# A change to a kernel

A Trainium2 kernel in Tile for eight cores. Each change is traced through the code before it is run; then its result is given, and at the end why.

## The inputs

From the reference program:

~~~python
kernel_name = 'mk_xattn_seq_d1_seqx_r2_40f633'
~~~

The reference program's inputs, by name, type and shape, before any split over the cores:

~~~text
x: bfloat16 [2, 2048, 640]
ctx_2048: bfloat16 [2, 154, 1024]
fside_S_0: bfloat16 [2048]
L0_xattn_W_q: bfloat16 [640, 640]
L0_xattn_W_k: bfloat16 [1024, 640]
L0_xattn_W_v: bfloat16 [1024, 640]
L0_xattn_W_k_ip: bfloat16 [1024, 640]
L0_xattn_W_v_ip: bfloat16 [1024, 640]
L0_xattn_W_out: bfloat16 [640, 640]
L0_xattn_b_out: bfloat16 [640]
~~~

## The kernel

This version passes the check below.

~~~python
from concourse import mybir
import concourse.bass as bass
from concourse.libnrt import PhysicalAddress, get_dma_mask_from_physical, logical_to_physical_core_id
F32 = mybir.dt.float32
BF = mybir.dt.bfloat16
AF = mybir.ActivationFunctionType
ALU = mybir.AluOpType
AX = mybir.AxisListType
ET = mybir.EngineType
EPS2 = 1e-24
LNS = 2.0 ** 20
SCALE = 32 ** -0.5
ZMIN, ZMAX = 1e-6, 1e15
RNMAX = (EPS2 * LNS) ** -0.5
GROUPS = [list(range(8))]
QUARTER = ("core_b", "hbm")
def input_shard_spec():
    return {
        "x": ("core_a", QUARTER, None),
        "ctx_2048": ("core_a", None, None),
        "fside_S_0": (QUARTER,),
        "L0_xattn_W_k": (None, QUARTER),
        "L0_xattn_W_v": (None, QUARTER),
        "L0_xattn_W_k_ip": (None, QUARTER),
        "L0_xattn_W_v_ip": (None, QUARTER),
    }
def _phys(arm, rank):
    base = arm.logical - arm.logical % 8
    return logical_to_physical_core_id(base + rank, arm.node_id_4, trn_type="TRN2")
def kernel(tc, ins, outs):
    nc = tc.nc
    out = outs[0]
    x = ins["x"].rearrange("b s c -> (b s) c").rearrange("(p k) c -> p k c", k=4)
    ctx = ins["ctx_2048"].rearrange("b t e -> (b t) e")
    out_t = out.rearrange("b s c -> (b s) c").rearrange("(r p k) c -> p r k c", p=128, k=4)
    with (
        tc.sbuf_pool(name="const", bufs=1) as cp,
        tc.sbuf_pool(name="work", bufs=2) as wp,
        tc.sbuf_pool(name="prod", bufs=8) as ep,
        tc.sbuf_pool(name="exact", bufs=1) as fp,
        tc.psum_pool(name="psc", bufs=2) as psc,
        tc.psum_pool(name="pgm", bufs=2) as pgm,
        tc.psum_pool(name="pgl", bufs=1) as pgl,
        tc.psum_pool(name="pvz", bufs=1) as pvz,
        tc.psum_pool(name="pmi", bufs=1) as pmi,
        tc.manual_schedule(engines={ET.PE, ET.Activation, ET.DVE, ET.Pool, ET.SP}),
    ):
        def ct(shape, dt, name):
            return cp.tile(shape, dt, name=name)
        V, A, T, P = nc.vector, nc.scalar, nc.tensor, nc.gpsimd
        ctxm = ct([128, 1024], BF, "ctxm")
        ctxl = ct([26, 1024], BF, "ctxl")
        wk, wv, wki, wvi = (ct([128, 8, 160], BF, n) for n in ("wk", "wv", "wki", "wvi"))
        wq = ct([128, 5, 640], BF, "wq")
        wout = ct([128, 5, 640], BF, "wout")
        xs = ct([128, 4, 640], BF, "xs")
        mask = ct([128, 4], BF, "mask")
        nc.sync.dma_start(out=ctxm[:], in_=ctx[0:128, :])
        nc.scalar.dma_start(out=ctxl[:], in_=ctx[128:154, :])
        for t, n in ((wk, "L0_xattn_W_k"), (wv, "L0_xattn_W_v"), (wki, "L0_xattn_W_k_ip"), (wvi, "L0_xattn_W_v_ip")):
            nc.sync.dma_start(out=t[:], in_=ins[n].rearrange("(p k) c -> p k c", k=8))
        nc.sync.dma_start(out=xs[:], in_=x)
        wq_t = ins["L0_xattn_W_q"].rearrange("(p k) c -> p k c", k=5)
        nc.sync.dma_start(out=wq[:, :, 0:256], in_=wq_t[:, :, 0:256])
        nc.sync.dma_start(out=wq[:, :, 256:640], in_=wq_t[:, :, 256:640])
        nc.sync.dma_start(out=mask[:], in_=ins["fside_S_0"].rearrange("(p k) -> p k", k=4))
        warm = ct([128, 512], BF, "warm")
        V.memset(warm[:], 0.0)
        ident = ct([128, 128], BF, "ident")
        P.memset(ident[:], 0.0)
        P.affine_select(out=ident[:], in_=ident[:], compare_op=ALU.not_equal, fill=1.0,
                        base=0, pattern=[[-1, 128]], channel_multiplier=1)
        ones = ct([128, 1], BF, "ones")
        kbd = ct([128, 5, 128], BF, "kbd")
        kip = ct([128, 5, 16], BF, "kip")
        vipt = ct([128, 480], BF, "vipt")
        gbd = ct([128, 128], BF, "gbd")
        bdv = ct([128, 5, 148], BF, "bdv")
        g2ml = ct([128, 32], BF, "g2ml")
        bdone = ct([128, 4], BF, "bdone")
        vmm = ct([128, 20, 37], BF, "vmm")
        V.memset(ones[:], 1.0)
        ipn = ct([68, 160], BF, "ipn")
        esel = ct([68, 8], BF, "esel")
        V.tensor_copy(esel[:, 0:4], ident[0:68, 64:68])
        V.tensor_copy(esel[:, 4:8], ident[0:68, 32:36])
        for t in (kbd, kip, vipt, gbd, g2ml, bdone, ipn):
            V.memset(t[:], 0.0)
        zsel = ct([128, 4], BF, "zsel")
        V.tensor_copy(zsel[:], ident[:, 22:128:32])
        for j in range(4):
            V.memset(bdone[32 * j:32 * j + 22, j:j + 1], 1.0)
            V.memset(gbd[32 * j:32 * j + 22, 32 * j + 22:32 * j + 23], 1.0)
        V.memset(g2ml[:, 22:23], 1.0)
        P.memset(bdv[:], 0.0)
        P.memset(vmm[:, :, 36:37], 1.0)
        for j in range(4):
            P.memset(bdv[32 * j:32 * j + 22, :, 37 * j + 36:37 * j + 37], 1.0)
        A.preload_act_table_set("natural_log_exp_and_others")
        pw = psc.tile([128, 512], F32, name="sc")
        for _ in range(8):
            T.matmul(pw[:], lhsT=warm[:, 0:128], rhs=warm[:], start=True, stop=True)
        junk = ct([26, 1024], BF, "junk")
        ssq = ct([26, 1], F32, "ssq")
        A.activation(junk[:], ctxl[:], AF.Square, accum_out=ssq[:])
        V.tensor_scalar(ssq[:], ssq[:], EPS2, None, ALU.max)
        rip = ct([26, 1], F32, "rip")
        A.activation(rip[:], ssq[:], AF.Ln, scale=LNS)
        A.activation(rip[:], rip[:], AF.Exp, scale=-0.5)
        rsel = ct([26, 4], BF, "rsel")
        V.tensor_scalar(rsel[:], ident[0:26, 22:26], rip[:], LNS ** 0.5, ALU.mult, ALU.mult)
        one26 = ct([26, 128], BF, "one26")
        V.memset(one26[:], 1.0)
        sel = ct([22, 4, 32], BF, "sel")
        V.memset(sel[:], 0.0)
        V.tensor_copy(sel[:, :, 0:22], ident[0:22, 0:22].unsqueeze(1).to_broadcast([22, 4, 22]))
        ctxT = ct([128, 8, 154], BF, "ctxT")
        for hf in range(4):
            pt = (psc if hf % 2 else pgm).tile([128, 2, 154], BF, name="sc" if hf % 2 else "gm")
            for k2 in range(2):
                k = hf * 2 + k2
                T.transpose(pt[:, k2, 0:128], ctxm[:, k::8], ident[:])
                T.transpose(pt[:, k2, 128:154], ctxl[:, k::8], ident[0:26, 0:26])
            (A.copy if hf in (1, 2) else V.tensor_copy)(ctxT[:, 2 * hf:2 * hf + 2, :], pt[:])
        kA = ct([128, 158], BF, "kA")
        kB = ct([32, 158], BF, "kB")
        vms = ct([128, 160], BF, "vms")
        vls = ct([22, 160], BF, "vls")
        pk = pvz.tile([128, 158], F32, name="vza")
        for k in range(8):
            T.matmul(pk[:, 0:150], lhsT=wk[:, k, 0:128], rhs=ctxT[:, k, 0:150], start=k == 0, stop=k == 7)
        pv = psc.tile([128, 160], F32, name="sc")
        for k in range(8):
            T.matmul(pv[:], lhsT=ctxT[:, k, 0:128], rhs=wv[:, k, :], start=k == 0, stop=k == 7)
        A.copy(vms[:], pv[:])
        p4 = pvz.tile([128, 160], F32, name="vzb")
        for k in range(8):
            for c0, w, lhsT, rhs in ((0, 22, ctxT[:, k, 128:150], wv[:, k, :]), (32, 4, ctxT[:, k, 150:154], wvi[:, k, :]),
                                     (64, 4, ctxT[:, k, 150:154], wki[:, k, :]), (96, 32, wk[:, k, 128:160], ctxT[:, k, 0:150])):
                T.matmul(p4[c0:c0 + w, 0:rhs.shape[-1]], lhsT=lhsT, rhs=rhs, start=k == 0, stop=k == 7, skip_group_check=True,
                         tile_position=(0, c0))
        V.tensor_copy(ipn[64:68, :], p4[64:68, :])
        V.tensor_copy(ipn[32:36, :], p4[32:36, :])
        V.tensor_copy(vls[:], p4[0:22, :])
        V.tensor_copy(kB[:, 0:150], p4[96:128, 0:150])
        pgx = pgm.tile([22, 26], F32, name="gm")
        for k in range(8):
            T.matmul(pgx[:], lhsT=ctxT[:, k, 128:150], rhs=ctxT[:, k, 128:154], start=k == 0, stop=k == 7)
        prip = pmi.tile([128, 4], F32, name="mi")
        T.matmul(prip[:], lhsT=one26[:], rhs=rsel[:], start=True, stop=True)
        pg = pgm.tile([128, 154], F32, name="gm")
        for k in range(8):
            T.matmul(pg[:], lhsT=ctxT[:, k, 0:128], rhs=ctxT[:, k, 0:154], start=k == 0, stop=k == 7)
        pi = pgl.tile([32, 8], F32, name="gl")
        T.matmul(pk[:, 150:158], lhsT=ipn[:, 0:128], rhs=esel[:], start=True, stop=True)
        T.matmul(pi[:], lhsT=ipn[:, 128:160], rhs=esel[:], start=True, stop=True)
        V.tensor_copy(kA[:], pk[:])
        V.tensor_copy(kB[:, 150:158], pi[:])
        kT = ct([128, 5, 158], BF, "kT")
        vm4 = ct([128, 640], BF, "vm4")
        vl4 = ct([22, 640], BF, "vl4")
        recv = [ct([128, 8, 640], BF, f"recv{i}") for i in range(4)]
        mine = [ct([128, 640], BF, f"mine{i}") for i in range(4)]
        with tc.collective(replica_groups=GROUPS, shared_outs=[kT[:], vm4[:], vl4[:], *[r[:] for r in recv]], sems=7) as cc:
            for arm in tc.SwitchCoreId([ET.Pool]):
                r = arm.logical % 8
                b, q = r // 4, r % 4
                me = _phys(arm, r)
                taken = 0
                transfers = []
                for q2 in range(4):
                    to = _phys(arm, b * 4 + q2)
                    pa = PhysicalAddress.from_phys(to, node_id=arm.node_id_4)
                    free = get_dma_mask_from_physical(me, to) & ~taken
                    es = [e for e in range(16) if free >> e & 1][:4]
                    assert len(es) == 4
                    m = sum(1 << e for e in es)
                    taken |= m
                    def D(ap):
                        return bass.Dst(ap, rid=pa.rid, pnc=pa.pnc, write_sem=cc.sems[4].sem)
                    pieces = [([vms[:]], [D(vm4[:, 160 * q:160 * q + 160])]),
                              ([vls[:]], [D(vl4[:, 160 * q:160 * q + 160])])]
                    for n in range(5):
                        g, j = divmod(5 * q + n, 4)
                        src = kA[32 * n:32 * n + 32, :] if n < 4 else kB[:]
                        pieces.append(([src], [D(kT[32 * j:32 * j + 32, g, :])]))
                    transfers.append(bass.RemoteDMATransfer(dma_engine_mask=m, pieces=pieces))
                cc.remote_dma_fused(transfers)
            P.memset(wout[0:1, 0, 0:1], 0.0)
            nc.sync.dma_start(out=wout[:], in_=ins["L0_xattn_W_out"].rearrange("(g p) c -> p g c", g=5))
            us = ct([81, 640], BF, "us")
            nc.sync.dma_start(out=us[80:81, :], in_=ins["L0_xattn_b_out"][:].unsqueeze(0))
            cc.wait_inc(cc.sems[4], 16, acquire=[kT[:], vm4[:], vl4[:]])
            xT = ct([128, 5, 512], BF, "xT")
            def xtr(k):
                pool, name = ((psc, "sc"), (psc, "sc"), (pvz, "vza"), (pvz, "vzb"), (pmi, "mi"))[k]
                pt = pool.tile([128, 512], BF, name=name)
                for st in range(4):
                    T.transpose(pt[:, st * 128:(st + 1) * 128], xs[:, st, k::5], ident[:])
                (V.tensor_copy if k % 2 == 0 else A.copy)(xT[:, k, :], pt[:])
            xtr(0)
            gls = ct([22, 26], BF, "gls")
            V.tensor_copy(gls[:], pgx[:])
            xtr(1)
            ripb = ct([128, 4], F32, "ripb")
            V.tensor_copy(ripb[:], prip[:])
            xtr(2)
            gmm = ct([128, 128], BF, "gmm")
            V.tensor_scalar(g2ml[:, 0:22], pg[:, 128:150], 2.0, None, ALU.mult)
            V.tensor_copy(gmm[:], pg[:, 0:128])
            V.tensor_tensor(vmm[:, :, 32:36], pg[:, 150:154].unsqueeze(1).to_broadcast([128, 20, 4]), ripb[:].unsqueeze(1).to_broadcast([128, 20, 4]), ALU.mult)
            xtr(3)
            pr = pgl.tile([128, 26], F32, name="gl")
            T.matmul(pr[:], lhsT=sel[:].rearrange("p a b -> p (a b)"), rhs=gls[:], start=True, stop=True)
            xtr(4)
            qT = ct([128, 5, 512], BF, "qT")
            def qproj(g):
                pq = (pgm if g == 0 else pmi).tile([128, 512], F32, name="gm" if g == 0 else "mi")
                for k in range(5):
                    T.matmul(pq[:], lhsT=wq[:, k, 128 * g:128 * g + 128], rhs=xT[:, k, :], start=k == 0, stop=k == 4)
                V.tensor_copy(qT[:, g, :], pq[:])
            qproj(0)
            for j in range(4):
                R = slice(32 * j, 32 * j + 32)
                P.tensor_copy(kbd[R, :, 32 * j:32 * j + 22], kT[R, :, 128:150])
            P.tensor_copy(vmm[:, :, 0:32], vm4[:].rearrange("p (h d) -> p h d", d=32))
            vlv = vl4[:].rearrange("p (g j d) -> p g j d", j=4, d=32)
            for j in range(4):
                R = slice(32 * j, 32 * j + 32)
                P.tensor_copy(bdv[32 * j:32 * j + 22, :, 37 * j:37 * j + 32], vlv[:, :, j, :])
            for j in range(4):
                R = slice(32 * j, 32 * j + 32)
                P.tensor_copy(kip[R, :, 4 * j:4 * j + 4], kT[R, :, 150:154])
            for j in range(4):
                R = slice(32 * j, 32 * j + 32)
                P.tensor_copy(vipt[R].rearrange("p (g c) -> p g c", c=96)[:, :, 4 * j:4 * j + 4], kT[R, :, 154:158])
            maskf = ct([128, 4], F32, "maskf")
            P.tensor_copy(maskf[:], mask[:])
            pipt = [ct([128, 81], BF, f"pip{n}") for n in range(2)]
            for t in pipt:
                P.memset(t[:, 80:81], 1.0)
            def build_us(hf):
                C = slice(320 * hf, 320 * hf + 320)
                pu = (psc if hf else pmi).tile([80, 320], F32, name="sc" if hf else "mi")
                for g in range(5):
                    T.matmul(pu[:], lhsT=vipt[:, 80 * g:80 * g + 80], rhs=wout[:, g, C], start=g == 0, stop=g == 4)
                V.tensor_copy(us[0:80, C], pu[:])
            em = [ct([128, 4, 512], BF, f"em{g}") for g in range(5)]
            eL = ct([128, 5, 512], BF, "eL")
            pL = ct([128, 5, 512], BF, "pL")
            pd0 = [ct([128, 4, 128], BF, f"pd0_{g}") for g in range(5)]
            gb0 = {g: ct([128, 4, 128], BF, f"gb0_{g}") for g in (0, 2)}
            rows = lambda i: slice(128 * i, 128 * i + 128)
            flat = lambda t: t.rearrange("p a b -> p (a b)")
            st_ = [dict() for _ in range(4)]
            def scores(g):
                ts = [pool.tile([128, 512], F32, name=name) for pool, name in ((psc, "sc"), (psc, "sc"), (pvz, "vza"), (pvz, "vzb"))]
                for j, t in enumerate(ts):
                    R = slice(32 * j, 32 * j + 32)
                    T.matmul(t[:], lhsT=kT[R, g, 0:128], rhs=qT[R, g, :], start=True, stop=True)
                for j, t in enumerate(ts):
                    A.activation(em[g][:, j, :], t[:], AF.Exp, scale=SCALE)
            def scores_left(g):
                t = pgm.tile([128, 512], F32, name="gm")
                T.matmul(t[:], lhsT=kbd[:, g, :], rhs=qT[:, g, :], start=True, stop=True)
                A.activation(eL[:, g, :], t[:], AF.Exp, scale=SCALE)
            def gram_left(g):
                gl = pgl.tile([128, 512], F32, name="gl")
                for j in range(4):
                    T.matmul(gl[32 * j:32 * j + 32, :], lhsT=g2ml[:], rhs=em[g][:, j, :], start=True, stop=False, skip_group_check=True)
                T.matmul(gl[:], lhsT=gbd[:], rhs=eL[:, g, :], start=False, stop=True, skip_group_check=True)
                V.tensor_tensor(pL[:, g, :], gl[:], eL[:, g, :], ALU.mult)
            def vz_of(i, g):
                S = st_[i]
                return (S["vza"], g) if g < 3 else (S["vzb"], g - 3)
            def gram_main(i, g, later=False):
                e = em[g][:, :, rows(i)]
                gm = pgm.tile([128, 4, 128], F32, name="gm")
                T.matmul(gm[:], lhsT=gmm[:], rhs=e, start=True, stop=True)
                st_[i]["pd", g] = pd = pd0[g] if i == 0 else ep.tile([128, 4, 128], BF, name="pd")
                if g in (0, 2):
                    gb = gb0[g] if i == 0 else ep.tile([128, 4, 128], BF, name="gb")
                    A.copy(gb[:], gm[:])
                    mult = lambda: P.tensor_tensor(pd[:], gb[:], e, ALU.mult)
                else:
                    mult = lambda: V.tensor_tensor(pd[:], gm[:], e, ALU.mult)
                if later:
                    return mult
                mult()
            def values(i, g):
                S = st_[i]
                if g == 0 and "vza" not in S:
                    S["vza"] = pvz.tile([128, 492], F32, name="vza")
                if g == 3 and "vzb" not in S:
                    S["vzb"] = pvz.tile([128, 428], F32, name="vzb")
                vz, gg = vz_of(i, g)
                ao = 444 if g < 3 else 296
                v = vz[:, 148 * gg:148 * gg + 148]
                T.matmul(v, lhsT=eL[:, g, rows(i)], rhs=bdv[:, g, :], start=gg == 0, stop=False, skip_group_check=True)
                for j in range(4):
                    T.matmul(v[:, 37 * j:37 * j + 37], lhsT=em[g][:, j, rows(i)], rhs=vmm[:, 4 * g + j, :], start=False, stop=True, skip_group_check=True)
                T.matmul(vz[:, ao + 16 * gg:ao + 16 * gg + 16], lhsT=qT[:, g, rows(i)], rhs=kip[:, g, :], start=False, stop=True, skip_group_check=True)
            def s_main(i, g):
                S = st_[i]
                if g == 0:
                    S["S"] = psc.tile([128, 20], F32, name="sc")
                pd = S["pd", g]
                for j in range(4):
                    c = 4 * g + j
                    T.matmul(S["S"][:, c:c + 1], lhsT=pd[:, j, :], rhs=ones[:], start=c == 0, stop=False, skip_group_check=True)
            def s_left(i):
                for g in range(5):
                    T.matmul(st_[i]["S"][:, 4 * g:4 * g + 4], lhsT=pL[:, g, rows(i)], rhs=bdone[:], start=False, stop=True, skip_group_check=True)
            okb = ct([128, 80], BF, "okb")
            def zsums(zs, g):
                for i in range(4):
                    c = 16 * g + 4 * i
                    T.matmul(zs[:, c:c + 4], lhsT=pL[:, g, rows(i)], rhs=zsel[:], start=c == 0, stop=True, skip_group_check=True)
            def zcheck(zs, c0, c1):
                zc = zs[:, c0:c1]
                ok = ct([128, c1 - c0], F32, f"ok{c0}")
                V.tensor_scalar(ok[:], zc, ZMIN, None, ALU.is_ge)
                V.scalar_tensor_tensor(okb[:, c0:c1], zc, ZMAX, ok[:], ALU.is_le, ALU.mult)
            def zcount():
                pc = pmi.tile([1, 80], F32, name="mi")
                T.matmul(pc[:], lhsT=ones[:], rhs=okb[:], start=True, stop=True)
                cnt = ct([1, 1], mybir.dt.int32, "cnt")
                with nc.allow_low_precision(reason="whole numbers up to 10240"):
                    V.tensor_reduce(cnt[:], pc[:], axis=AX.X, op=ALU.add)
                return cnt
            def exact(cnt):
                n_ok = nc.values_load(cnt[:], engines=(ET.PE, ET.Activation, ET.DVE, ET.Pool))
                with tc.If(n_ok < 10240, preferred_fallthrough_block=True):
                    for g in range(5):
                        t = psc.tile([128, 512], F32, name="sc")
                        T.matmul(t[:], lhsT=kbd[:, g, :], rhs=qT[:, g, :], start=True, stop=True)
                        low = fp.tile([128, 512], F32, name="low")
                        V.tensor_copy(low[:], t[:])
                        for j in range(4):
                            R, RL = slice(32 * j, 32 * j + 32), slice(32 * j, 32 * j + 22)
                            t = psc.tile([128, 512], F32, name="sc")
                            T.matmul(t[:], lhsT=kT[R, g, 0:128], rhs=qT[R, g, :], start=True, stop=True)
                            raw, mxa, lft, mxl = (fp.tile([128, 512], F32, name=n) for n in ("raw", "mxa", "lft", "mxl"))
                            V.tensor_copy(raw[:], t[:])
                            P.memset(lft[:], -3e38)
                            P.tensor_copy(lft[0:22], low[RL])
                            P.partition_all_reduce(mxl[:], lft[:], 128, bass.bass_isa.ReduceOp.max)
                            P.partition_all_reduce(mxa[:], raw[:], 128, bass.bass_isa.ReduceOp.max)
                            V.tensor_tensor(mxa[:], mxa[:], mxl[:], ALU.max)
                            V.tensor_tensor(raw[:], raw[:], mxa[:], ALU.subtract)
                            V.tensor_tensor(low[RL], low[RL], mxa[RL], ALU.subtract)
                            A.activation(em[g][:, j, :], raw[:], AF.Exp, scale=SCALE)
                        A.activation(eL[:, g, :], low[:], AF.Exp, scale=SCALE)
                        gram_left(g)
                        gram_main(0, g, later=g == 2)
                        values(0, g)
                    run(norm(0, 0), norm(0, 1))
            def state(i):
                S = st_[i]
                for n, sh, dt in (("zr", [128, 20], F32), ("zr2", [128, 20], F32), ("sn", [128, 20, 4], F32), ("rn", [128, 20], F32),
                                  ("at", [128, 20, 32], BF), ("asb", [128, 20, 4], F32)):
                    S[n] = wp.tile(sh, dt, name=n)
            def norm(i, part):
                S = st_[i]
                vz, h0, nh = (S["vzb"], 12, 8) if part else (S["vza"], 0, 12)
                H = slice(h0, h0 + nh)
                t = vz[:, 0:37 * nh].rearrange("p (h c) -> p h c", c=37)
                zr = S["zr"]
                def over_z(dst, src, w):
                    V.tensor_tensor(dst, src, zr[:, H].unsqueeze(2).to_broadcast([128, nh, w]), ALU.mult)
                return [lambda: V.reciprocal(zr[:, H], t[:, :, 36]),
                        lambda: V.tensor_copy(S["asb"][:, H, :], vz[:, 37 * nh:41 * nh].rearrange("p (h n) -> p h n", n=4)),
                        lambda: V.tensor_tensor(S["zr2"][:, H], zr[:, H], zr[:, H], ALU.mult),
                        lambda: over_z(S["sn"][:, H, :], t[:, :, 32:36], 4),
                        lambda: over_z(S["at"][:, H, :], t[:, :, 0:32], 32)]
            def at_pool(i, part):
                S = st_[i]
                vz, h0, nh = (S["vzb"], 12, 8) if part else (S["vza"], 0, 12)
                H = slice(h0, h0 + nh)
                if not part:
                    S["vs"] = wp.tile([128, 20, 32], F32, name="vs")
                A.copy(S["vs"][:, H, :], vz[:, 0:37 * nh].rearrange("p (h c) -> p h c", c=37)[:, :, 0:32])
                S["atp", part] = lambda: P.tensor_tensor(S["at"][:, H, :], S["vs"][:, H, :], S["zr"][:, H].unsqueeze(2).to_broadcast([128, nh, 32]), ALU.mult)
            def norms(i):
                rn = st_[i]["rn"]
                V.scalar_tensor_tensor(rn[:], st_[i]["S"][:], 1e-30, st_[i]["zr2"][:], ALU.max, ALU.mult)
                A.activation(rn[:], rn[:], AF.Ln, scale=LNS)
                A.activation(rn[:], rn[:], AF.Exp, scale=-0.5)
            def fuse(i):
                S = st_[i]
                f = wp.tile([128, 20, 4], F32, name="f")
                mx = wp.tile([128, 20], F32, name="mx")
                S["pe"] = pe = wp.tile([128, 20, 4], F32, name="pe")
                def last():
                    V.tensor_tensor(f[:], f[:], mx[:].unsqueeze(2).to_broadcast([128, 20, 4]), ALU.subtract)
                    A.activation(pe[:], f[:], AF.Exp, scale=0.5 * LNS ** 0.5)
                return [lambda: V.scalar_tensor_tensor(f[:], S["rn"][:].unsqueeze(2).to_broadcast([128, 20, 4]), RNMAX, S["sn"][:], ALU.min, ALU.mult),
                        lambda: V.scalar_tensor_tensor(f[:], S["asb"][:], 2.0 * SCALE * LNS ** -0.5, f[:], ALU.mult, ALU.add),
                        lambda: V.tensor_reduce(mx[:], f[:], axis=AX.X, op=ALU.max),
                        last]
            def ip_probs(i):
                S = st_[i]
                sm = wp.tile([128, 20], F32, name="sm")
                pip = pipt[i % 2][:, 0:80].rearrange("p (h n) -> p h n", n=4)
                return [lambda: V.tensor_reduce(sm[:], S["pe"][:], axis=AX.X, op=ALU.add),
                        lambda: V.reciprocal(sm[:], sm[:]),
                        lambda: V.scalar_tensor_tensor(pip, S["pe"][:], maskf[:, i:i + 1], sm[:].unsqueeze(2).to_broadcast([128, 20, 4]), ALU.mult, ALU.mult)]
            def run(*lists):
                for k in range(max(map(len, lists))):
                    for ops in lists:
                        if k < len(ops):
                            ops[k]()
            def tr_at(i, g0=0, g1=5):
                S = st_[i]
                pt = psc.tile([128, 5, 128], BF, name="sc")
                atf = flat(S["at"][:])
                for g in range(g0, g1):
                    T.transpose(pt[:, g, :], atf[:, 128 * g:128 * g + 128], ident[:])
                if g0 == 0:
                    S["aT"] = wp.tile([128, 5, 128], BF, name="aT")
                A.copy(S["aT"][:, g0:g1, :], pt[:, g0:g1, :])
            def tr_ip(i):
                S = st_[i]
                pt = psc.tile([81, 128], BF, name="sc")
                T.transpose(pt[:], pipt[i % 2][:], ident[:])
                S["pT"] = pT = wp.tile([81, 128], BF, name="pT")
                A.copy(pT[:], pt[:])
            def direct(i):
                return i > 0
            def residual(i, hf):
                S = st_[i]
                if i == 3:
                    po = (pgm if hf else pvz).tile([128, 320], F32, name="gm" if hf else "vza")
                else:
                    po = (pgl if hf else pmi).tile([128, 320], F32, name="gl" if hf else "mi")
                S["po", hf] = po
                if direct(i):
                    T.matmul(po[:], lhsT=ident[:], rhs=xs[:, i, 320 * hf:320 * hf + 320], start=True, stop=False)
            def outproj(i, hf, g0=0, g1=5):
                S = st_[i]
                for g in range(g0, g1):
                    T.matmul(S["po", hf][:], lhsT=S["aT"][:, g, :], rhs=wout[:, g, 320 * hf:320 * hf + 320], start=g == 0 and not direct(i), stop=False)
            def outproj_ip(i, hf):
                S = st_[i]
                C = slice(320 * hf, 320 * hf + 320)
                po = S["po", hf]
                T.matmul(po[:], lhsT=S["pT"][:], rhs=us[:, C], start=False, stop=True)
                if direct(i):
                    (V.tensor_copy if (i, hf) in ((2, 1), (3, 0)) else A.copy)(mine[i][:, C], po[:])
                else:
                    tmp = wp.tile([128, 320], F32, name="tmp")
                    A.copy(tmp[:], po[:])
                    P.tensor_tensor(mine[i][:, C], tmp[:], xs[:, i, C], ALU.add)
            def send(i, parts=((0, 640),)):
                for arm in tc.SwitchCoreId([ET.Pool, ET.SP]):
                    r = arm.logical % 8
                    root = _phys(arm, 0)
                    masks = [get_dma_mask_from_physical(_phys(arm, q), root) for q in range(8)]
                    arrivals = sum(bin(m).count("1") for m in masks[1:])
                    for n, (c0, c1) in enumerate(parts):
                        C = slice(c0, c1)
                        if r == 0:
                            nc.sync.dma_start(out=out_t[:, 0, i, C], in_=mine[i][:, C])
                        else:
                            pa = PhysicalAddress.from_phys(root, node_id=arm.node_id_4)
                            cc.remote_dma(recv[i][:, r, C], mine[i][:, C], remote_sem=cc.sems[i + n * (2 if i == 3 else 4)], pid=pa.pnc,
                                          routing_id=pa.rid, dma_engine_mask=masks[r])
                    if r == 0:
                        for n, (c0, c1) in enumerate(parts):
                            C = slice(c0, c1)
                            cc.wait_inc(cc.sems[i + n * (2 if i == 3 else 4)], arrivals, acquire=[recv[i][:, :, C]])
                            nc.sync.dma_start(out=out_t[:, 1:8, i, C], in_=recv[i][:, 1:8, C])
            def keep_busy(n):
                pw = psc.tile([128, 512], F32, name="sc")
                for _ in range(n):
                    T.matmul(pw[:], lhsT=warm[:, 0:128], rhs=warm[:], start=True, stop=True)
            qproj(1)
            for j in range(4):
                R = slice(32 * j, 32 * j + 32)
                V.tensor_copy(gbd[R, 32 * j:32 * j + 22], pr[R, 0:22])
            for j in range(4):
                R = slice(32 * j, 32 * j + 32)
                V.tensor_tensor(bdv[R, :, 37 * j + 32:37 * j + 36], pr[R, 22:26].unsqueeze(1).to_broadcast([32, 5, 4]), ripb[R].unsqueeze(1).to_broadcast([32, 5, 4]), ALU.mult)
            for g in range(5):
                scores(g)
                if 0 < g < 4:
                    gram_left(g - 1)
                scores_left(g)
                if g == 4:
                    gram_left(3)
                if g < 3:
                    qproj(g + 2)
                elif g == 3:
                    build_us(0)
            build_us(1)
            state(0)
            gram_left(4)
            gram_main(0, 0)
            gram_main(0, 1)
            values(0, 0)
            zs = psc.tile([128, 80], F32, name="sc")
            for g in range(5):
                zsums(zs, g)
            zcheck(zs, 0, 80)
            gram_main(0, 3)
            values(0, 1)
            cnt = zcount()
            gram_main(0, 4)
            values(0, 2)
            gram_2 = gram_main(0, 2, later=True)
            values(0, 3)
            values(0, 4)
            exact(cnt)
            run(norm(0, 0))
            run(norm(0, 1))
            gram_2()
            gram_main(1, 0)
            for g in (0, 1, 3):
                s_main(0, g)
            values(1, 0)
            values(1, 1)
            s_main(0, 2)
            for i in range(1, 4):
                p = i - 1
                state(i)
                s_main(p, 4)
                s_left(p)
                norms(p)
                gram_main(i, 1)
                values(i, 2)
                tr_at(p)
                gram_main(i, 2)
                run(fuse(p), norm(i, 0)[:4])
                gram_main(i, 3)
                values(i, 3)
                residual(p, 0)
                if i == 3:
                    break
                outproj(p, 0)
                run(ip_probs(p), norm(i, 0)[4:])
                gram_main(i, 4)
                values(i, 4)
                residual(p, 1)
                outproj(p, 1)
                s_main(i, 0)
                s_main(i, 1)
                values(i + 1, 0)
                tr_ip(p)
                gram_main(i + 1, 0)
                values(i + 1, 1)
                s_main(i, 2)
                s_main(i, 3)
                run(norm(i, 1))
                outproj_ip(p, 0)
                outproj_ip(p, 1)
                send(p)
            at_pool(3, 0)
            st_[3]["atp", 0]()
            outproj(2, 0, 0, 3)
            gram_main(3, 4)
            outproj(2, 0, 3, 5)
            values(3, 4)
            for g in range(5):
                s_main(3, g)
            s_left(3)
            zr, asb, zr2, sn = norm(3, 1)[:4]
            sm, rsm, pip = ip_probs(2)
            run([sm, zr, rsm, zr2, asb])
            at_pool(3, 1)
            st_[3]["atp", 1]()
            norms(3)
            run([pip, sn])
            residual(2, 1)
            outproj(2, 1)
            tr_ip(2)
            tr_at(3, 0, 3)
            outproj_ip(2, 0)
            run(fuse(3))
            outproj_ip(2, 1)
            send(2, ((0, 320), (320, 640)))
            residual(3, 1)
            tr_at(3, 3, 5)
            outproj(3, 1)
            residual(3, 0)
            run(ip_probs(3))
            outproj(3, 0, 0, 3)
            tr_ip(3)
            outproj(3, 0, 3, 4)
            outproj_ip(3, 1)
            outproj(3, 0, 4, 5)
            outproj_ip(3, 0)
            send(3, ((320, 640), (0, 320)))
~~~

## The check

Each version is built for the chip and then run in the instruction-level simulator with its race detector on. The run must end, and the outputs must be finite and agree with the reference within bounds. A version can fail by a data race, a semaphore race, a deadlock, NaN or inf, wrong values, a read of memory that it has not written, or a refusal by the build. The simulator fills memory that was never written with NaN and refuses most reads of bytes that still belong to an earlier tile. Tile gives a tile its slot at its first write; tiles of one tag take their slots in the order in which the code first writes them, while other ready work may be reordered; a deadlock over slots is found when the kernel is built.

## Change 1, to the kernel above

~~~diff
--- before.py
+++ after.py
@@ -161,7 +161,7 @@
         vl4 = ct([22, 640], BF, "vl4")
         recv = [ct([128, 8, 640], BF, f"recv{i}") for i in range(4)]
         mine = [ct([128, 640], BF, f"mine{i}") for i in range(4)]
-        with tc.collective(replica_groups=GROUPS, shared_outs=[kT[:], vm4[:], vl4[:], *[r[:] for r in recv]], sems=7) as cc:
+        with tc.collective(replica_groups=GROUPS, shared_outs=[kT[:], vm4[:], vl4[:], *[r[:] for r in recv]], sems=10) as cc:
             for arm in tc.SwitchCoreId([ET.Pool]):
                 r = arm.logical % 8
                 b, q = r // 4, r % 4
@@ -451,25 +451,28 @@
                     tmp = wp.tile([128, 320], F32, name="tmp")
                     A.copy(tmp[:], po[:])
                     P.tensor_tensor(mine[i][:, C], tmp[:], xs[:, i, C], ALU.add)
-            def send(i, parts=((0, 640),)):
+            def send(*blocks):
                 for arm in tc.SwitchCoreId([ET.Pool, ET.SP]):
                     r = arm.logical % 8
                     root = _phys(arm, 0)
                     masks = [get_dma_mask_from_physical(_phys(arm, q), root) for q in range(8)]
-                    arrivals = sum(bin(m).count("1") for m in masks[1:])
-                    for n, (c0, c1) in enumerate(parts):
-                        C = slice(c0, c1)
+                    for i in blocks:
+                        full, halves = ((0, 640, i),), ((0, 640, 5 + i),)
+                        if i == 3:
+                            halves = ((320, 640, 8), (0, 320, 9))
                         if r == 0:
-                            nc.sync.dma_start(out=out_t[:, 0, i, C], in_=mine[i][:, C])
+                            nc.sync.dma_start(out=out_t[:, 0, i, :], in_=mine[i][:])
+                            for q0, q1, parts in ((1, 4, full), (4, 8, halves)):
+                                arrivals = sum(bin(m).count("1") for m in masks[q0:q1])
+                                for c0, c1, n in parts:
+                                    got = recv[i][:, q0:q1, c0:c1]
+                                    cc.wait_inc(cc.sems[n], arrivals, acquire=[got])
+                                    nc.sync.dma_start(out=out_t[:, q0:q1, i, c0:c1], in_=got)
                         else:
                             pa = PhysicalAddress.from_phys(root, node_id=arm.node_id_4)
-                            cc.remote_dma(recv[i][:, r, C], mine[i][:, C], remote_sem=cc.sems[i + n * (2 if i == 3 else 4)], pid=pa.pnc,
-                                          routing_id=pa.rid, dma_engine_mask=masks[r])
-                    if r == 0:
-                        for n, (c0, c1) in enumerate(parts):
-                            C = slice(c0, c1)
-                            cc.wait_inc(cc.sems[i + n * (2 if i == 3 else 4)], arrivals, acquire=[recv[i][:, :, C]])
-                            nc.sync.dma_start(out=out_t[:, 1:8, i, C], in_=recv[i][:, 1:8, C])
+                            for c0, c1, n in full if r < 4 else halves:
+                                cc.remote_dma(recv[i][:, r, c0:c1], mine[i][:, c0:c1], remote_sem=cc.sems[n], pid=pa.pnc,
+                                              routing_id=pa.rid, dma_engine_mask=masks[r])
             def keep_busy(n):
                 pw = psc.tile([128, 512], F32, name="sc")
                 for _ in range(n):
@@ -577,7 +580,6 @@
             outproj_ip(2, 0)
             run(fuse(3))
             outproj_ip(2, 1)
-            send(2, ((0, 320), (320, 640)))
             residual(3, 1)
             tr_at(3, 3, 5)
             outproj(3, 1)
@@ -589,4 +591,4 @@
             outproj_ip(3, 1)
             outproj(3, 0, 4, 5)
             outproj_ip(3, 0)
-            send(3, ((320, 640), (0, 320)))
+            send(2, 3)
~~~

### Trace

1. The hunks in order.
 - `sems=7` becomes `sems=10`: the collective's semaphore list only.
 - `send` takes blocks instead of one block with parts. Core 0's wait for cores 1..7 splits into rows 1..3 and rows 4..7 of `recv[i]`. The semaphore indices change, the acquired regions change, and the stores to `out_t` are split the same way. Senders choose `full` or `halves` by `r < 4`.
 - `send(2, ((0, 320), (320, 640)))` disappears from the tail.
 - The last line becomes `send(2, 3)`. No PSUM tile, pool tag or tile shape changes.

2. Are the semaphore indices in range and distinct? For each block, `full, halves = ((0, 640, i),), ((0, 640, 5 + i),)`.
 - i=0 gives 0 and 5, i=1 gives 1 and 6, i=2 gives 2 and 7.
 - i=3 gives 3 for `full`. `halves` would be 8, but is replaced by `((320, 640, 8), (0, 320, 9))`.
 - The set used is {0,1,2,3,5,6,7,8,9}, and the key/value exchange keeps `write_sem=cc.sems[4].sem`.

 That makes ten distinct indices, 0 to 9, which `sems=10` holds exactly. Three more is a small growth beside the 256 on the core, of which some are reserved. No index is met twice by different blocks.

3. Do the counts match the increments? Take core 0 in block 0.
 - The first trip of the inner loop is `(1, 4, full)`, with `arrivals` as the bit count of `masks[1]`, `masks[2]`, `masks[3]`. Senders r=1,2,3 take `full if r < 4 else halves`, so each issues one transfer on `cc.sems[0]` with `dma_engine_mask=masks[r]`.
 - The second trip is `(4, 8, halves)`, with the bits of `masks[4]` to `masks[7]`. Senders 4..7 each issue one transfer on `cc.sems[5]`.
 - The passing code equates one transfer with the bit count of its mask: it sums over `masks[1:]` once per part. The new sum uses the same unit per transfer, over exactly the senders of that semaphore.

 The wait can be met only when every engine of every sender in the group has posted.

4. Block 3, the last trip. For `(4, 8, halves)` the loop over parts runs twice: (320, 640, 8), then (0, 320, 9). Each waits for the bits of `masks[4:8]`. Sender r=5 issues columns 320..639 on semaphore 8, then 0..319 on semaphore 9, each with `masks[5]`. The two transfers of one sender may finish in either order, since the DMA page of the Trainium skill says that two DMAs through one engine are not ordered. Does that matter? Each part has its own semaphore, so an early second part cannot fill the first part's count. Cores 1..3 send one whole row on semaphore 3. Every semaphore is waited on once, so no later wait reuses an old value.

5. Are all bytes that core 0 reads covered by an acquire? `got = recv[i][:, q0:q1, c0:c1]` is both acquired and stored from.
 - Rows 1..3, columns 0..639: semaphore `i`.
 - Rows 4..7: 0..639 for blocks 0 to 2; 320..639 then 0..319 for block 3.

 The old store read rows 1:8. The new union is rows 1..7 at all columns, and row 0 of `recv`, which nobody writes, is not read. `recv[i][:, r, c0:c1]` places each sender in its own row, inside the right group. Nothing unwritten is read.

6. Shapes of the stores. `out_t` is p r k c, so `out_t[:, q0:q1, i, c0:c1]` is [128, 3, 640], [128, 4, 640] or [128, 4, 320], the shape of `got` each time. `out_t[:, 0, i, :]` and `mine[i][:]` are both [128, 640] bf16 on the source side. Is the dtype pairing or issuing engine new? It is still `nc.sync.dma_start` from the same tensors, with no transpose, accumulate or new dtype. Output rows 0, 1..3 and 4..7 are disjoint, so stores that finish out of order do not overlap.

7. Does each send still follow the writes of `mine`? For block 2, `outproj_ip(2, 0)` writes columns 0..319 by `A.copy` and `outproj_ip(2, 1)` writes 320..639 by `V.tensor_copy`. Both come before the last line. For block 3, `outproj_ip(3, 1)` uses `A.copy` and `outproj_ip(3, 0)` uses `V.tensor_copy`, and both precede `send(2, 3)`. A whole-row transfer therefore depends on two engines' writes. Blocks 0 and 1 already send 640 columns written by two instructions, and the dependency tracking follows accesses to the tile. `mine` is a bufs=1 constant tile with a name per block, so deferring block 2 cannot meet a slot reuse.

8. Coverage of blocks: the loop runs i=1, 2, 3 and breaks at i=3 before its `send(p)`. So `send(0)` and `send(1)` come from the loop, and `send(2, 3)` completes the set. No block is lost or repeated. Inside `send`, `i` is local, and the names `n`, `parts`, `c0` and `c1` are rebound before each use. `for c0, c1, n in full if r < 4 else halves` parses as a conditional expression.

9. Could the order of waits hang? Core 0 in the merged arm: store row 0 of block 2, wait 2, store, wait 7, store, then row 0 of block 3, wait 3, wait 8, wait 9. Senders hold no wait for core 0's stores within `send`; their Pool transfers need their own `mine`. Core 0 waits for block 2 before storing its own block 3, but no other core needs that store. Between the removed call and the end, is any Pool or SP instruction needed by the compute? `outproj_ip(3, ...)` takes the `direct` path with V and A, and `residual`, `tr_at`, `tr_ip` and `ip_probs` use T, V and A. None of this compute waits on the moved sends, so no cycle forms.

10. Could the acquires of one `recv[i]` conflict with the earlier store still reading it? Rows 1..3 and 4..7 are disjoint bytes, and in block 3 the two column ranges are disjoint. If tracking were coarser, the second wait would follow a store that ends by itself: a delay, not a deadlock. The remote write into rows 4..7 may land during the first store, but on bytes that this store does not touch.

11. Weighing. Indices, counts, regions, shapes and order all close. The riskiest new access is core 0's read of `recv[3][:, 4:8, 320:640]` while the other half is in flight; `halves = ((320, 640, 8), (0, 320, 9))` closes it with a separate semaphore for each half. What remains is the unprinted handling inside the collective of ten semaphores and partial-row acquires. The forecast is a pass.

Verdict before the run: it passes the check (chance of passing: 88 in 100).

### Result

The version passed the check.

## Why change 1 passed

A near version failed with a semaphore race:

~~~text
concourse.bass_interp.WorkerRaceCondition: Worker process crashed during simulation: 1 (exit code 1)
Worker 1 raised bass_rust.SemaphoreRace: core 4 (I-1801) increments semaphore 105:collective_4_88 from 16 to 24 and is ordered neither after Pool's earlier waits for it nor after every update those waits counted: on hardware it may be what one of them saw instead.
~~~

From that version to this one:

~~~diff
--- before.py
+++ after.py
@@ -162,5 +162,5 @@
         recv = [ct([128, 8, 640], BF, f"recv{i}") for i in range(4)]
         mine = [ct([128, 640], BF, f"mine{i}") for i in range(4)]
-        with tc.collective(replica_groups=GROUPS, shared_outs=[kT[:], vm4[:], vl4[:], *[r[:] for r in recv]], sems=9) as cc:
+        with tc.collective(replica_groups=GROUPS, shared_outs=[kT[:], vm4[:], vl4[:], *[r[:] for r in recv]], sems=10) as cc:
             for arm in tc.SwitchCoreId([ET.Pool]):
                 r = arm.logical % 8
@@ -458,7 +458,7 @@
                     masks = [get_dma_mask_from_physical(_phys(arm, q), root) for q in range(8)]
                     for i in blocks:
-                        full, halves = ((0, 640, i),), ((0, 640, 4 + i),)
+                        full, halves = ((0, 640, i),), ((0, 640, 5 + i),)
                         if i == 3:
-                            halves = ((320, 640, 7), (0, 320, 8))
+                            halves = ((320, 640, 8), (0, 320, 9))
                         if r == 0:
                             nc.sync.dma_start(out=out_t[:, 0, i, :], in_=mine[i][:])
~~~

The version holds because each announced count on core 0 has a semaphore of its own. The closest risk is `cc.sems[4]`, already used by the key and value exchange (`write_sem=cc.sems[4].sem`, `cc.wait_inc(cc.sems[4], 16, ...)`). The line `full, halves = ((0, 640, i),), ((0, 640, 5 + i),)` skips it. Blocks 0 to 2 use 5, 6, 7, block 3 uses 8 and 9, and `sems=10` supplies slots 0 to 9.

The near version had `4 + i` and `sems=9`, so block 0's sends from cores 4 to 7 landed on semaphore 4. Its message names core 4 raising `collective_4_88` from 16 to 24, unordered after Pool's earlier waits for it. The receiver is core 0, the target of every transfer in `send`, whose Pool copies of `kT` and `vm4` wait for that 16. Core 0's exchange comes from cores 0 to 3 (`b * 4 + q2`), four engines each, 16 in all. Nothing orders core 4's output send after that wait, or after every increment it counts, so those increments could stand in for missing key or value arrivals.

The rule, in the message, is that an increment must be ordered after the waits it could satisfy, or after every update those waits counted. Whether the early increment ever occurs on a chip is not run.

The trace in hindsight. Step 2 decided it: it listed the output indices and set them against `write_sem=cc.sems[4].sem`. Step 9's "wait 2, store" is really the store itself waiting, since `cc.wait_inc` only announces a count. Step 3 took one transfer as the bit count of its mask from the passing code. Step 10 guessed at tracking granularity, and step 11 left ten semaphores and partial-row acquires open; the pass shows that none of these fails in the simulator, but not how fine the tracking is. Step 11 called block 3's split halves riskiest, while the near version broke at block 0's index.

To carry over. When a change adds remote semaphore indices computed from a block number, list every index beside those already used by other exchanges in the same collective. Where two share one, check that something orders the later sender after the earlier wait, or after every increment which that wait counted.
